# A change to a kernel

A Trainium2 kernel in raw Bass. Each change is traced through the code before it is run; then its result is given, and at the end why.

## The inputs

The reference program's inputs, by name, type and shape:

~~~text
L0_attn_x: float32 [2, 1024, 256]
L0_attn_Wq: float32 [2048, 256]
L0_attn_Wk: float32 [512, 256]
L0_attn_Wv: float32 [512, 256]
L0_attn_Wo: float32 [256, 2048]
L0_ffn_w_gate: float32 [256, 1024]
L0_ffn_w_up: float32 [256, 1024]
L0_ffn_w_down: float32 [1024, 256]
L0_c: float32 [2, 256]
L0_wmod: float32 [256, 1536]
L1_attn_Wk: float32 [256, 256]
L1_attn_Wv: float32 [256, 256]
L1_attn_Wo: float32 [256, 256]
L1_attn_ln_gamma: float32 [256]
L1_attn_ln_beta: float32 [256]
L1_ffn_gate_w: float32 [256, 8]
L1_ffn_w1: float32 [8, 256, 128]
L1_ffn_b1: float32 [8, 128]
L1_ffn_w2: float32 [8, 128, 256]
L1_ffn_b2: float32 [8, 256]
L1_ffn_shared_w1: float32 [256, 256]
L1_ffn_shared_b1: float32 [256]
L1_ffn_shared_w2: float32 [256, 256]
L1_ffn_shared_b2: float32 [256]
L1_c: float32 [2, 256]
L1_wmod: float32 [256, 1536]
~~~

## The kernel

This version passes the check below. Parts that the changes do not touch are left out, as marked.

~~~python
from contextlib import ExitStack
import numpy as np
import concourse.bass as bass
from concourse import mybir
F32 = mybir.dt.float32
F32R = mybir.dt.float32r
BF16 = mybir.dt.bfloat16
U32 = mybir.dt.uint32
ALU = mybir.AluOpType
ACT = mybir.ActivationFunctionType
AX = mybir.AxisListType
P = 128
B, S, D = 2, 1024, 256
KD = D // P
NC = S // P
NT = B * NC
LN_EPS = 1e-5
H, KVH, HD = 16, 4, 128
REP = H // KVH
GW = REP * HD
QKV = (H + 2 * KVH) * HD
DEN_EPS = 1e-6
VW = HD + 1
FI = 1024
NM = FI // P
TH = 16
TD = D // TH
MB = 16
NMB = P // MB
INV_N = 2.0 / (MB * TD)
E, EH = 8, 128
GT = 4
NG = NT // GT
WCH = 512
SA, CA, GA, SB_, CB, GB = range(6)
def at(c, b, per, k):
    return c * (2 * per) + (per * b + k)
def nth(b, n):
    return n * B + (b + 1 - B)
# ... lines 40 to 42 left out
class Program:
    def __init__(self, nc, a, out, keep):
        self.nc, self.a, self.out, self.keep = nc, a, out, keep
    def sem(self, name):
        return self.keep.enter_context(self.nc.semaphore(name))
    def run(self):
        nc = self.nc
        def sb(name, shape, dt=F32):
            return self.keep.enter_context(nc.sbuf_tensor(name, shape, dt))
        self.x = sb("x_sb", [P, NT, D])
        self.ident = sb("ident", [P, P])
        self.mod_t = sb("mod_t", [P, 2, 6 * KD, B])
# ... lines 55 to 57 left out
        self.w_hi, self.w_lo = sb("w_hi", [P, KD, QKV], F32R), sb("w_lo", [P, KD, QKV], F32R)
# ... lines 59 to 65 left out
        self.w_ready = self.sem("w_ready")
# ... lines 67 to 75 left out
    def load_chunk(self, sp, n, src, width=WCH):
# ... lines 77 to 79 left out
    def chunk_high(self, engine, n, col, width=WCH):
# ... lines 81 to 98 left out
        mod_t, gate_b, s = self.mod_t, self.gate_b, sems
# ... lines 100 to 121 left out
                    dve.tensor_scalar(v, v, 1.0, None, ALU.add).then_inc(s["mod_done"], 1)
# ... lines 123 to 168 left out
            pool.tensor_tensor(veps[:, 0, b:b + 1], mv[:, 0, b, 1:2], self.eps[:], ALU.add).then_inc(s["x_veps"], 1)
            pool.wait_ge(s["x_veps"], nth(b, n))
            pool.tensor_tensor(rstd[:, 0, b:b + 1], veps[:, 0, b:b + 1], self.half[:], ALU.pow).then_inc(s["x_rstd"], 1)
# ... lines 172 to 178 left out
    def attention_phase(self):
        nc, a = self.nc, self.a
        x, ident, mod_t, gate_b, half, eps = self.x, self.ident, self.mod_t, self.gate_b, self.half, self.eps
        NW = QKV // WCH
        RI = 1 + KVH
        with ExitStack() as ctx:
            def sb(name, shape, dt=F32):
                return ctx.enter_context(nc.sbuf_tensor(name, shape, dt))
            def ps(name, shape, dt=F32):
                return ctx.enter_context(nc.psum_tensor(name, shape, dt))
# ... lines 189 to 201 left out
            t1, t2 = sb("rope_cos", [P, 2, GW]), sb("rope_sin", [P, 2, GW])
# ... lines 203 to 213 left out
            turn = ps("turn", [P, 2, 512])
# ... lines 215 to 282 left out
                def add_rope(item, parity, drained, first=False):
                    pool.wait_ge(s["proj_free"], drained)
                    if not first:
                        pool.wait_ge(s["feat_done"], item - 1)
                    pool.tensor_tensor(y[:, parity], t1[:, parity], t2[:, parity], ALU.add).then_inc(s["y_done"], 1)
# ... lines 288 to 306 left out
                def drain_norm(n, parity, bank, b):
                    act.wait_ge(s["turn_full"], n + 1)
                    for k in range(KD):
                        i = act.activation(h[:, parity, k, :], turn[:, bank, k * P:(k + 1) * P], ACT.Identity,
                                           bias=mod_t[:, 0, SA * KD + k, b:b + 1], scale=mod_t[:, 0, CA * KD + k, b:b + 1])
                    i.then_inc(s["turn_free"], 1)
# ... lines 313 to 319 left out
                act.wait_ge(msem["mod_done"], 1)
# ... lines 321 to 365 left out
                def split(n, parity, drained):
                    dve.wait_ge(s["turn_free"], drained)
                    dve.tensor_copy(h_hi[:, parity], h[:, parity]).then_inc(s["hi_done"], 1)
                    dve.wait_ge(s["hi_done"], n)
                    dve.tensor_tensor(h_lo[:, parity], h[:, parity], h_hi[:, parity].bitcast(F32),
                                      ALU.subtract).then_inc(s["hl_done"], 1)
# ... lines 372 to 385 left out
                def keep_v(parity, bank, n):
                    dve.wait_ge(s["proj_full"], n + 1)
                    dve.tensor_copy(v[:, parity, :, 0:HD], proj[:, bank, :].rearrange("p (g d) -> p g d", d=HD)
                                    ).then_inc(s["proj_free"], 1)
# ... lines 390 to 510 left out
                    dve.tensor_tensor(xt, xt, dx[:], ALU.add).then_inc(s["x_done"], 1)
# ... lines 512 to 515 left out
            def _(pe):
# ... lines 517 to 520 left out
                def norm_turn(n, parity, bank, norms):
                    pe.wait_ge(s["xn_done"], norms)
                    pe.wait_ge(s["turn_free"], n + 1)
                    for k in range(KD):
                        t = pe.transpose(turn[:, bank, k * P:(k + 1) * P], xn[:, parity, k * P:(k + 1) * P], ident[:])
                    t.then_inc(s["turn_full"], 1)
                def project(parity, j, bank, n):
                    pe.wait_ge(s["proj_free"], n + 1)
                    cols = slice(j * 512, (j + 1) * 512)
                    passes = [(h_hi, w_hi), (h_hi, w_lo), (h_lo, w_hi)]
                    for i, (hh, ww) in enumerate(passes):
                        for k in range(KD):
                            mm = pe.matmul(proj[:, bank, :], hh[:, parity, k, :], ww[:, k, cols],
                                           start=(i == 0 and k == 0), stop=(i == 2 and k == KD - 1))
                    mm.then_inc(s["proj_full"], 1)
# ... lines 536 to 548 left out
                def step(c, b, nxt, norm_on):
# ... lines 550 to 566 left out
                    def numerators(g):
                        pe.wait_ge(s["score_free"], 2 + at(c, b, KVH, g + 1))
                        pe.wait_ge(s["num_free"], at(c, b, KVH + 1, g + 1))
                        for r in range(REP):
                            dst = num[:, r // 2, (r % 2) * VW:(r % 2 + 1) * VW]
                            pe.matmul(dst, am[:, g % 2, r * P:(r + 1) * P], v[:, b, g, :], start=True, stop=False)
                            mm = pe.matmul(dst, q_t[:, g, r * P:(r + 1) * P], state[:, b, g, :], start=False, stop=True)
# ... lines 574 to 605 left out
                    for g in range(KVH):
                        mm = pe.matmul(num[:, g // 2, (g % 2) * VW:(g % 2 + 1) * VW], feat[:, b, 0, g * P:(g + 1) * P],
# ... lines 608 to 617 left out
                    for i in range(H):
                        mm = pe.matmul(proj[:, b, 0:D], o_t[:, i, :], wo[:, i, :],
                                       start=(i == 0), stop=(i == H - 1))
                    mm.then_inc(s["proj_full"], 1)
                walk(pe, step)
    def ffn_phase(self):
        nc, a = self.nc, self.a
        x, ident, mod_t, gate_b = self.x, self.ident, self.mod_t, self.gate_b
        TOK = GT * P
        NQ = NM // 4
        self.small_in = self.sem("scan_small_in")
        self.scan_small = [self.keep.enter_context(nc.sbuf_tensor(n, shape, F32)) for n, shape in (
            ("t_cos", [P, NC, TD // 2]), ("t_sin", [P, NC, TD]), ("t_wo", [P, KD, D]), ("ln_gamma", [P, KD]),
            ("ln_beta", [P, KD]))]
        self.t_stats, self.t_mv, self.t_veps, self.t_rstd, self.t_xn, self.blocks, self.ident_n, self.rows_of = [
# ... lines 633 to 639 stand in the diff
            def ps(name, shape, dt=F32):
                return ctx.enter_context(nc.psum_tensor(name, shape, dt))
            w_hi, w_lo = self.w_hi, self.w_lo
            wmod = sb("f_wmod", [P, KD, 6 * D])
            wd = sb("wd_sb", [P, NM, D])
            xn = self.g_xn
            h = sb("f_h", [P, KD, TOK])
            h_hi, h_lo = sb("f_h_hi", [P, 2, KD, TOK], F32R), sb("f_h_lo", [P, 2, KD, TOK], F32R)
            sg = sb("silu_gate", [P, 2, TOK])
            hid = sb("hidden", [P, 2, NM, TOK])
            mag = sb("magnitude", [P, NM, TOK])
            beats = sb("beats", [P, 6, TOK], BF16)
            wins = sb("wins", [P, 4, TOK], BF16)
            part = sb("wins_part", [P, 4, TOK], BF16)
            dx = sb("f_dx", [P, 2, D])
            turn = ps("f_turn", [P, 2, 512])
            gate, up = ps("gate_ps2", [P, 2, 512]), ps("up_ps", [P, 2, 512])
            rows = ps("f_rows", [P, 2, 512])
            s = self.ffn_s
# ... lines 659 to 664 stand in the diff
                scratch[:, 0:2 * B * D].rearrange("p (i d) -> p i d", i=2),
                scratch[:, 2 * B * D:4 * B * D].rearrange("p (i d) -> p i d", i=2))
            WKV = self.wkv_col = 2 * FI
            NCH = QKV // WCH + 2 * FI // WCH
            self.chunks = NCH + 1
            self.stage_for(ctx, "f_stage", NCH, 1)
            block = ctx.enter_context(nc.Block())
            @block.sync
            def _(sp):
                sp.dma_start(wd[:], a["wd"].rearrange("(m p) n -> p m n", p=P)).then_inc(s["wd_in"], 16)
                sp.dma_start(wmod[:], a["wmod"][1].rearrange("(k p) n -> p k n", p=P)).then_inc(s["wmod_in"], 16)
                self.load_chunk(sp, NCH, a["wkv1"])
                cos, sin, wo, ln_g, ln_b = self.scan_small
                sp.dma_start(cos[:], a["cos1"].rearrange("(c p) d -> p c d", p=P)).then_inc(self.small_in, 16)
                sp.dma_start(sin[:], a["sin1"].rearrange("(c p) d -> p c d", p=P)).then_inc(self.small_in, 16)
                sp.dma_start(wo[:], a["wo1"].rearrange("(k p) n -> p k n", p=P)).then_inc(self.small_in, 16)
# ... lines 681 to 686 stand in the diff
                blocks, rows_of = self.blocks, self.rows_of
                rstd_of(pool, 1)
                pool.memset(blocks[:], INV_N).then_inc(const_step, 1)
                pool.memset(rows_of[:], 1.0).then_inc(const_step, 1)
                pool.memset(self.ident_n[:], 0.0).then_inc(const_step, 1)
                pool.wait_ge(const_step, 3)
                n = 3
                for base, sign in ((0, 1), (MB - 1, -1)):
                    for dst, pattern in ((blocks[:].rearrange("p (h e) -> p h e", e=TD), [[-sign * TD, P // TD], [0, TD]]),
                                         (rows_of[:], [[-sign * MB, NMB]])):
                        pool.affine_select(out=dst, in_=dst, compare_op=ALU.is_ge, fill=0.0, base=base,
                                           pattern=pattern, channel_multiplier=sign).then_inc(const_step, 1)
                    n += 2
# ... lines 700 to 717 stand in the diff
                def drain_norm(g):
                    b = g * GT // NC
                    for k in range(KD):
                        act.wait_ge(s["turn_full"], KD * g + k + 1)
                        if g:
                            act.wait_ge(s["hl_done"], g)
                        act.activation(h[:, k, :], turn[:, k, :], ACT.Identity,
                                       bias=mod_t[:, 0, SB_ * KD + k, b:b + 1],
                                       scale=mod_t[:, 0, CB * KD + k, b:b + 1]).then_inc(s["h_done"], 1)
                def magnitude(g, m):
                    n = g * NM + m
                    act.wait_ge(s["hid_done"], n + 1)
# ... lines 730 to 732 left out
                drain_norm(0)
                for g in range(NG):
                    for m in range(NM):
                        n = g * NM + m
                        act.wait_ge(s["gate_full"], n + 1)
                        if n >= 2:
                            act.wait_ge(s["hid_done"], n - 1)
                        act.activation(sg[:, n % 2], gate[:, n % 2, :], ACT.Silu).then_inc(s["silu_done"], 1)
                        if n:
                            magnitude((n - 1) // NM, (n - 1) % NM)
# ... lines 743 to 749 stand in the diff
                    dve.wait_ge(s["h_done"], KD * (g + 1))
                    dve.tensor_copy(h_hi[:, g % 2], h[:]).then_inc(s["hi_done"], 1)
                    dve.wait_ge(s["hi_done"], g + 1)
                    dve.tensor_tensor(h_lo[:, g % 2], h[:], h_hi[:, g % 2].bitcast(F32), ALU.subtract
                                      ).then_inc(s["hl_done"], 1)
                def pick(g, q):
                    m0 = 4 * q
                    pairs = [(0, 1), (0, 2), (0, 3), (1, 2), (1, 3), (2, 3)]
                    c = {pr: beats[:, i] for i, pr in enumerate(pairs)}
# ... lines 759 to 779 left out
                    for i, bound, o in tests:
                        def keep(i=i, bound=bound, o=o):
# ... lines 782 to 800 left out
                for g in range(NG):
                    for m in range(NM):
# ... lines 803 to 807 left out
                        dve.tensor_tensor(hid[:, g % 2, m], up[:, n % 2, :], sg[:, n % 2], ALU.mult
                                          ).then_inc(s["hid_done"], 1)
                        if m % 4 == 0 and n:
                            ops = pick((n - 4) // NM, (n - 4) % NM // 4)
# ... lines 812 to 814 left out
                        if g == 2 and m == 3:
                            self.split_chunk(dve, NCH, WKV)
                        norms_at, split_at, centre_at = (2, 3, 3) if g == 0 else (4, 5, 6)
                        if m == norms_at and g + 2 < NG:
                            norms(dve, g + 2)
                        if m == split_at and g + 1 < NG:
                            split(g + 1)
                        if m == centre_at and g + 2 < NG:
# ... lines 823 to 841 stand in the diff
            @block.tensor
            def _(pe):
                def norm_turn(g):
                    pe.wait_ge(s["xn_done"], GT * (g + 1))
                    for k in range(KD):
                        if g:
                            pe.wait_ge(s["h_done"], KD * (g - 1) + k + 1)
                        for i in range(GT):
                            t = pe.transpose(turn[:, k, i * P:(i + 1) * P], xn[:, i, k * P:(k + 1) * P], ident[:])
                        t.then_inc(s["turn_full"], 1)
                def hidden(g, m):
                    n = g * NM + m
                    for dst, off, full, used in ((gate, 0, "gate_full", "silu_done"), (up, FI, "up_full", "hid_done")):
# ... lines 855 to 857 left out
                        for i, (ww, hh) in enumerate([(w_hi, h_hi), (w_lo, h_hi), (w_hi, h_lo)]):
                            for k in range(KD):
                                mm = pe.matmul(dst[:, n % 2, :], ww[:, k, cols], hh[:, g % 2, k, :],
                                               start=(i == 0 and k == 0), stop=(i == 2 and k == KD - 1))
                        mm.then_inc(s[full], 1)
                def down(g, i, ms=range(NM)):
# ... lines 864 to 867 left out
                    for m in ms:
                        mm = pe.matmul(rows[:, n % 2, 0:D], hid[:, g % 2, m, i * P:(i + 1) * P], wd[:, m, :],
                                       start=(m == 0), stop=(m == NM - 1))
                    if ms[-1] == NM - 1:
                        mm.then_inc(s["rows_full"], 1)
                norm_turn(0)
                for g in range(NG):
                    pe.wait_ge(s["hl_done"], g + 1)
                    for m in range(NM):
                        hidden(g, m)
                        if m == 1 and g + 1 < NG:
                            norm_turn(g + 1)
                        if m >= NM - GT and g:
                            pe.wait_ge(s["wd_in"], 16)
                            down(g - 1, m - (NM - GT))
                pe.wait_ge(s["wmod_in"], 16)
# ... lines 884 to 891 stand in the diff
                    down(NG - 1, i, range(NM // 2, NM))
                for i in range(2, GT):
                    down(NG - 1, i)
    def scan_phase(self):
        nc, a = self.nc, self.a
        x, ident, mod_t, gate_b, half, eps = self.x, self.ident, self.mod_t, self.gate_b, self.half, self.eps
        NH = E + 2
        self.moe_s = self.group_sems("m_", "const_made logit_full logit_kept top_step gate_step ratio_done gates_done "
                                     "gturn_full gturn_done hid_full act_done shared_full shared_kept expert_full "
                                     "acc_step dx_done x_done out_done")
        self.e_h, self.e_h_hi, self.e_h_lo = [
            self.keep.enter_context(nc.sbuf_tensor(n, shape, dt)) for n, shape, dt in (
                ("m_h", [P, KD, GT * P], F32), ("m_h_hi", [P, 2, KD, GT * P], F32R), ("m_h_lo", [P, 2, KD, GT * P], F32R))]
        self.moe_in = self.sem("moe_in")
        self.moe_small = [self.keep.enter_context(nc.sbuf_tensor(n, shape, F32)) for n, shape in (
            ("w2_sb", [P, NH, D]), ("b1_sb", [P, NH]), ("b2_sb", [P, D]), ("gate_w_sb", [P, KD, E]))]
        with ExitStack() as ctx:
            def sb(name, shape, dt=F32):
                return ctx.enter_context(nc.sbuf_tensor(name, shape, dt))
            def ps(name, shape, dt=F32):
                return ctx.enter_context(nc.psum_tensor(name, shape, dt))
            w_cols = slice(self.wkv_col, self.wkv_col + 2 * D)
            w_hi, w_lo = self.w_hi[:, :, w_cols], self.w_lo[:, :, w_cols]
            cos, sin, wo, ln_g, ln_b = self.scan_small
            NCH = self.chunks
            blocks, ident_n = self.blocks, self.ident_n
            stats, mv, veps, rstd = self.t_stats, self.t_mv, self.t_veps, self.t_rstd
            U = B * KD
            UP = P // U
            xn, zn = self.t_xn, sb("t_zn", [P, B, D])
# ... lines 922 to 928 stand in the diff
            w = sb("t_w", [P, U, P])
            zs = sb("t_z", [P, B, D])
            o_t = sb("t_o", [P, B, KD, P])
            dx = sb("t_dx", [P, B, D])
# ... lines 933 to 939 stand in the diff
            self.stage_for(ctx, "t_stage", NCH, 3)
            x_norm, x_aggregate, x_rstd_of, x_centre = self.scan_norm_ops()
            x_stat, xn_done = self.scan_s["x_stat"], self.scan_s["xn_done"]
            e_s = self.moe_s
# ... lines 944 to 958 stand in the diff
            def flat(ap):
                return ap.rearrange("p o d -> p (o d)")
            def unit(b, k, rows=MB):
                return slice(UP * (b * KD + k), UP * (b * KD + k) + rows)
            @block.sync
# ... lines 964 to 972 stand in the diff
                    sp.wait_ge(kv_out[b], 16 * (c + 1))
                    for k in range(KD):
                        src = kv_dram[q, b].rearrange("(n s) (k d) -> k s n d", n=NMB, k=KD)[k]
                        sp.dma_start(kv_r[unit(b, k), q].rearrange("s n u e -> s n (u e)"), src).then_inc(kv_in[b], 16)
                def u_rows_out(c):
                    q = c % 2
                    sp.wait_ge(u_done, (c + 1) * NMB)
                    for b in range(B):
                        for k in range(KD):
                            dst = u_dram[q, b].rearrange("(n s) (k d) -> k s n d", n=NMB, k=KD)[k]
                            sp.dma_start(dst, u_r[unit(b, k), q]).then_inc(u_out[b], 16)
                def u_rows_back(c):
                    for b in range(B):
                        if c >= 2:
                            sp.wait_ge(z_kept, nth(b, c - 1))
                        sp.wait_ge(u_out[b], 16 * KD * (c + 1))
                        sp.dma_start(u_tok[:, c % 2, b], u_dram[c % 2, b]).then_inc(u_in[b], 16)
                def last_rows(n):
                    c = NC - 1
                    sp.wait_ge(u_done, c * NMB + n + 1)
                    for b in range(B):
                        for k in range(KD):
                            sp.dma_start(u_tok[n * MB:(n + 1) * MB, c % 2, b, k * P:(k + 1) * P], u_r[unit(b, k), c % 2, n]
                                         ).then_inc(last_in[b], 16)
                sp.wait_ge(zeroed, 1)
                for b in range(B):
                    kv_rows(0, b)
# ... lines 1000 to 1006 stand in the diff
                        u_rows_out(c - 1)
                        if c + 1 < NC:
                            u_rows_back(c - 1)
                    if c + 1 < NC:
                        for b in range(B):
# ... lines 1012 to 1014 left out
                    if c in (1, 2, 3):
                        i = c - 1
                        wide = min(WCH, NH * P - i * WCH)
                        self.load_chunk(sp, NCH + i, a["w1"][:, i * WCH:i * WCH + wide], wide)
                sp.wait_ge(z_kept, nth(1, NC - 2))
                for n in range(NMB):
                    last_rows(n)
                    if n == 1:
# ... lines 1023 to 1029 stand in the diff
                    pool.tensor_tensor(h_lo[:, b], h[:, b], h_hi[:, b].bitcast(F32), ALU.subtract).then_inc(hl_done, 1)
                def keep_z(c, b):
                    if c + 1 < NC:
                        pool.wait_ge(u_in[b], 16 * (c + 1))
                    else:
                        pool.wait_ge(last_in[b], 16 * KD * NMB)
                    if c:
                        pool.wait_ge(zn_done, nth(b, c))
                    pool.tensor_tensor(zs[:, b].rearrange("p (k e) -> p k e", k=KD), kv[:, c % 2, b, :, 1],
                                       u_tok[:, c % 2, b].rearrange("p (k e) -> p k e", k=KD), ALU.subtract).then_inc(z_kept, 1)
                def z_rstd_of(c, b):
                    pool.wait_ge(z_aggr, nth(b, c + 1))
                    pool.tensor_tensor(veps[:, 1, b:b + 1], mv[:, 1, b, 1:2], eps[:], ALU.add).then_inc(zv_done, 1)
                    pool.wait_ge(zv_done, nth(b, c + 1))
                    pool.tensor_tensor(rstd[:, 1, b:b + 1], veps[:, 1, b:b + 1], half[:], ALU.pow).then_inc(z_rstd, 1)
                def add_rope(c, b):
                    pool.wait_ge(rope_done, nth(b, c + 1))
                    if c >= 2:
                        pool.wait_ge(k_turned, nth(b, c - 1))
                        pool.wait_ge(kv_out[b], 16 * (c - 1))
                    pool.tensor_tensor(kv[:, c % 2, b, :, 0], t1[:, b].rearrange("p (k e) -> p k e", k=KD),
                                       t2[:, b].rearrange("p (k e) -> p k e", k=KD), ALU.add).then_inc(kr_done, 1)
                def add_rows(c, b):
                    pool.wait_ge(dx_done, nth(b, c + 1))
# ... lines 1054 to 1067 stand in the diff
                        for b in range(B):
                            x_rstd_of(pool, b, c + 3)
                    if nxt:
                        add_rope(c + 1, 0)
                    if prev:
                        for b in range(B):
                            keep_z(c - 1, b)
                    if nxt:
                        add_rope(c + 1, 1)
# ... lines 1077 to 1103 left out
            def _(act):
                def drain_norm(c, b):
                    act.wait_ge(xn_turned, nth(b, c + 1))
                    if c:
                        act.wait_ge(hl_done, nth(b, c))
                    for k in range(KD):
                        i = act.activation(h[:, b, k], kv_ps[:, b, k * P:(k + 1) * P], ACT.Identity,
                                           bias=mod_t[:, 1, SA * KD + k, b:b + 1], scale=mod_t[:, 1, CA * KD + k, b:b + 1])
                    i.then_inc(h_done, 1)
                def high(c, b):
                    act.wait_ge(h_done, nth(b, c + 1))
                    if c:
                        act.wait_ge(proj_full, nth(b, c))
                    act.activation(h_hi[:, b], h[:, b], ACT.Copy).then_inc(hi_done, 1)
                def drain_out(c, b):
                    act.wait_ge(zn_turned, c + 1)
                    if c:
                        act.wait_ge(rows_full, nth(b, c))
                    for k in range(KD):
                        i = act.activation(o_t[:, b, k], turn[:, b * D + k * P:b * D + (k + 1) * P], ACT.Identity,
                                           bias=ln_b[:, k:k + 1], scale=ln_g[:, k:k + 1])
                    i.then_inc(o_done, 1)
                def keep_v(c, b):
                    act.wait_ge(rope_done, nth(b, c + 1))
                    if c >= 2:
                        act.wait_ge(z_kept, nth(b, c - 1))
                    act.activation(kv[:, c % 2, b, :, 1], kv_ps[:, b, D:2 * D].rearrange("p (k e) -> p k e", k=KD), ACT.Copy
                                   ).then_inc(v_kept, 1)
                def keep_k(c, b):
                    act.wait_ge(k_turned, nth(b, c + 1))
                    if c >= 2:
# ... lines 1135 to 1145 stand in the diff
                    drain_norm(1, b)
                    high(1, b)
                for c in range(NC):
                    nxt, ahead = c + 1 < NC, c + 2 < NC
                    if c >= 2:
                        for b in range(B):
                            drain_out(c - 2, b)
                    if nxt:
                        for b in range(B):
                            keep_v(c + 1, b)
                        for b in range(B):
                            keep_k(c + 1, b)
                    if ahead:
                        for b in range(B):
                            drain_norm(c + 2, b)
                            high(c + 2, b)
# ... lines 1162 to 1172 left out
            def _(dve):
# ... lines 1174 to 1203 left out
                def rope_cos(c, b):
                    dve.wait_ge(proj_full, nth(b, c + 1))
                    if c:
                        dve.wait_ge(kr_done, nth(b, c))
                    hd = TD // 2
                    cc = flat(cos[:, bass.ds(c, 1), :]).unsqueeze(1).broadcast_to([P, 2 * TH, hd])
                    dve.tensor_tensor(t1[:, b].rearrange("p (g d) -> p g d", d=hd),
                                      kv_ps[:, b, 0:D].rearrange("p (g d) -> p g d", d=hd), cc, ALU.mult)
                def rope_sin(c, b):
                    hd = TD // 2
                    ss = sin[:, bass.ds(c, 1), :].rearrange("p o (u d) -> p (o u) d", u=2).unsqueeze(1)
                    dve.tensor_tensor(t2[:, b].rearrange("p (g u d) -> p g u d", u=2, d=hd),
                                      kv_ps[:, b, 0:D].rearrange("p (g u d) -> p g u d", u=2, d=hd)[:, :, ::-1, :],
                                      ss.broadcast_to([P, TH, 2, hd]), ALU.mult).then_inc(rope_done, 1)
                def e_norm(i):
                    dve.wait_ge(x_done, nth(0, i + 1))
# ... lines 1220 to 1223 left out
                def e_centre(i):
                    dve.wait_ge(e_s["rstd_done"], 1)
                    dve.tensor_scalar(self.g_xn[:, i, :], x[:, i, :], self.g_mv[:, i, 0:1], self.g_rstd[:, i:i + 1],
                                      ALU.subtract, ALU.mult).then_inc(e_s["xn_done"], 1)
                for b in range(B):
                    x_norm(dve, 1, b)
                dve.wait_ge(x_stat, nth(1, 2))
# ... lines 1231 to 1243 stand in the diff
                        if n == 0 and ahead:
                            x_norm(dve, c + 2, 0)
                        if n == 1 and ahead:
                            dve.wait_ge(x_stat, nth(1, c + 3))
                            for b in range(B):
                                x_aggregate(dve, b)
                        if n == 2 and nxt:
                            rope_sin(c + 1, 0)
                        if n == 3 and nxt:
                            rope_cos(c + 1, 1)
# ... lines 1254 to 1309 left out
            def _(pe):
                def norm_turn(c):
                    for b in range(B):
                        pe.wait_ge(xn_done, nth(b, c + 1))
                        if c >= 1:
                            pe.wait_ge(kt_done, nth(b, c))
                        for k in range(KD):
                            t = pe.transpose(kv_ps[:, b, k * P:(k + 1) * P], xn[:, b, k * P:(k + 1) * P], ident[:])
                        t.then_inc(xn_turned, 1)
# ... lines 1319 to 1332 left out
                def project(c, b, i):
                    hh, ww = [(h_hi, w_hi), (h_hi, w_lo), (h_lo, w_hi)][i]
                    if i == 0:
                        pe.wait_ge(hi_done, nth(b, c + 1))
                    if i == 2:
                        pe.wait_ge(hl_done, nth(b, c + 1))
                    for k in range(KD):
                        mm = pe.matmul(kv_ps[:, b, :], hh[:, b, k], ww[:, k, :],
                                       start=(i == 0 and k == 0), stop=(i == 2 and k == KD - 1))
                    if i == 2:
                        mm.then_inc(proj_full, 1)
                def out_rows(c, b, k):
                    if k == 0:
                        pe.wait_ge(o_done, nth(1, c + 1))
                    mm = pe.matmul(turn[:, b * D:(b + 1) * D], o_t[:, b, k], wo[:, k, :], start=(k == 0), stop=(k == KD - 1))
                    if k == KD - 1:
                        mm.then_inc(rows_full, 1)
                def values(c, n):
                    pe.wait_ge(w_done, c * NMB + n + 1)
                    if n == 0:
                        pe.wait_ge(kt_done, nth(1, c + 1))
                        if c == 0:
                            pe.wait_ge(zeroed, 2)
                    for j in range(U):
                        col = j * P + n * MB
                        mm = pe.matmul(z_ps[UP * j:UP * (j + 1), 0:P], k_t[:, c % 2, col:col + UP], w[:, j],
                                       start=True, stop=True)
                    mm.then_inc(z_full, 1)
                def gradient(c, n):
                    pe.wait_ge(u_done, c * NMB + n + 1)
                    if n == 0:
                        for b in range(B):
                            pe.wait_ge(kv_in[b], 16 * KD * (c + 1))
                    for j in range(U):
                        rows = slice(UP * j, UP * j + MB)
# ... lines 1368 to 1388 stand in the diff
                def idle_w(times):
                    for _ in range(times):
                        pe.matmul(z_ps[:, P:2 * P], ident[:], blocks[:], start=True, stop=True)
                for c in range(NC):
                    prev, nxt, ahead = c > 0, c + 1 < NC, c + 2 < NC
                    def beside_u(n):
                        long = n < 3 and nxt or n in (3, 4) and c >= 2
                        if n < 3 and nxt:
                            project(c + 1, n // 2, (0, 2, 1)[n])
# ... lines 1398 to 1446 left out
    def drain_group_norm(self, act, g, turn):
        s, b = self.moe_s, g * GT // NC
        for k in range(KD):
# ... lines 1450 to 1453 left out
            act.activation(self.e_h[:, k, :], turn[:, k, :], ACT.Identity,
                           bias=self.mod_t[:, 1, SB_ * KD + k, b:b + 1],
                           scale=self.mod_t[:, 1, CB * KD + k, b:b + 1]).then_inc(s["h_done"], 1)
    def split_group(self, dve, g):
        s, h_hi = self.moe_s, self.e_h_hi[:, g % 2]
        dve.wait_ge(s["h_done"], KD * (g + 1))
        dve.tensor_copy(h_hi, self.e_h[:]).then_inc(s["hi_done"], 1)
# ... lines 1461 to 1463 left out
    def moe_phase(self):
        nc = self.nc
        x, ident, gate_b = self.x, self.ident, self.gate_b
        TOK = GT * P
        NH = E + 2
        out = self.out.rearrange("b (c p) d -> p (b c) d", p=P)
        with ExitStack() as ctx:
            def sb(name, shape, dt=F32):
                return ctx.enter_context(nc.sbuf_tensor(name, shape, dt))
            def ps(name, shape, dt=F32):
                return ctx.enter_context(nc.psum_tensor(name, shape, dt))
            w_hi, w_lo = self.w_hi, self.w_lo
            w2, b1, b2, gw = self.moe_small
            h, h_hi, h_lo = self.e_h, self.e_h_hi, self.e_h_lo
# ... lines 1478 to 1489 left out
            turn = ps("m_turn", [P, 2, 512])
# ... lines 1491 to 1498 left out
            def _(sp):
# ... lines 1500 to 1504 left out
            def _(pool):
# ... lines 1506 to 1513 left out
                    pool.tensor_tensor(x[:, n, :], x[:, n, :], dx[:, n % 2], ALU.add).then_inc(s["x_done"], 1)
# ... lines 1515 to 1525 left out
            def _(act):
# ... lines 1527 to 1552 left out
            def _(dve):
# ... lines 1554 to 1695 left out
    sin = np.sin(angle)
# ... lines 1697 to 1701 left out
    cos, sin = rope_tables(S, HD)
# ... lines 1703 to 1730 left out
~~~

## The check

Each version is built for the chip and then run in the instruction-level simulator with its race detector on. The run must end, and the outputs must be finite and agree with the reference within bounds. A version can fail by a data race, a semaphore race, a deadlock, NaN or inf, wrong values, a read of memory that it has not written, or a refusal by the build. The simulator fills memory that was never written with NaN and refuses most reads of bytes that still belong to an earlier tile.

## Change 1, to the kernel above

~~~diff
--- before.py
+++ after.py
@@ -633,7 +633,11 @@
             self.keep.enter_context(nc.sbuf_tensor(n, shape, F32)) for n, shape in (
                 ("t_stats", [P, 2, B, 6]), ("t_mv", [P, 2, B, 2]), ("t_veps", [P, 2, B]), ("t_rstd", [P, 2, B]),
                 ("t_xn", [P, B, D]), ("head_blocks", [P, P]), ("ident_n", [P, P]), ("rows_of", [P, NMB]))]
-        self.scan_s = {n: self.sem("t_" + n) for n in "x_stat x_aggr x_veps x_rstd xn_done const_step".split()}
+        self.t_kv = self.keep.enter_context(nc.sbuf_tensor("t_kv", [P, 2, B, KD, 2, P], F32))
+        self.kv_dram = nc.dram_tensor("kv_scratch", (2, B, P, KD * 2 * P), F32, kind="Internal").ap()
+        self.scan_s = {n: self.sem("t_" + n) for n in
+                       "x_stat x_aggr x_veps x_rstd xn_done const_step xn_turned h_done hi_done hl_done proj_full "
+                       "rope_done v_kept kr_done kv_out0 kv_out1".split()}
         with ExitStack() as ctx:
             def sb(name, shape, dt=F32):
                 return ctx.enter_context(nc.sbuf_tensor(name, shape, dt))
@@ -659,6 +663,13 @@
             norms, rstd_of, centre = self.group_norm(s)
             scan_norm, scan_aggregate, scan_rstd, scan_centre = self.scan_norm_ops()
             msem = self.modulation_sems(1)
+            t = self.scan_s
+            t_h = h[:, 0, :].rearrange("p (b k t) -> p b k t", b=B, k=KD)
+            t_hi = h_hi[:, 0, 0, :].rearrange("p (b k t) -> p b k t", b=B, k=KD)
+            t_lo = h_lo[:, 0, 0, :].rearrange("p (b k t) -> p b k t", b=B, k=KD)
+            t_t1 = sg[:, 0].rearrange("p (b d) -> p b d", b=B)
+            t_t2 = sg[:, 1].rearrange("p (b d) -> p b d", b=B)
+            kv = self.t_kv
             scratch = hid[:].rearrange("p i m t -> p (i m t)")
             pe_vectors, pe_gates, dve_vectors, dve_gates, act_gates = self.modulation(
                 1, wmod, self.scond, self.wide, msem, turn[:, 0, :], up[:],
@@ -681,6 +692,11 @@
                 with nc.allow_non_contiguous_dma(reason="two vectors of 256"):
                     sp.dma_start(ln_g[:], a["ln_g"].rearrange("(k p) -> p k", p=P)).then_inc(self.small_in, 16)
                     sp.dma_start(ln_b[:], a["ln_b"].rearrange("(k p) -> p k", p=P)).then_inc(self.small_in, 16)
+                for b in range(B):
+                    sp.wait_ge(t["kr_done"], b + 1)
+                    sp.wait_ge(t["v_kept"], b + 1)
+                    sp.dma_start(self.kv_dram[0, b], kv[:, 0, b].rearrange("p k u e -> p (k u e)")
+                                 ).then_inc(t[f"kv_out{b}"], 16)
             @block.gpsimd
             def _(pool):
                 const_step = self.scan_s["const_step"]
@@ -700,18 +716,27 @@
                     pool.wait_ge(const_step, n)
                 pool.affine_select(out=self.ident_n[:], in_=self.ident_n[:], compare_op=ALU.not_equal, fill=1.0 / INV_N,
                                    base=0, pattern=[[-1, P]], channel_multiplier=1).then_inc(const_step, 1)
-                def add_rows(g):
-                    for i in range(GT):
+                def add_rows(g, rows=range(GT)):
+                    for i in rows:
                         n = g * GT + i
                         pool.wait_ge(s["dx_done"], n + 1)
                         pool.tensor_tensor(x[:, n, :], x[:, n, :], dx[:, n % 2], ALU.add).then_inc(s["x_done"], 1)
-                for g in range(NG):
+                for g in range(NG - 1):
                     if g + 2 < NG:
                         rstd_of(pool, g + 2)
                     if g:
                         add_rows(g - 1)
+                add_rows(NG - 2, range(GT - 1))
                 for b in range(B):
                     scan_rstd(pool, b, 1)
+                add_rows(NG - 2, range(GT - 1, GT))
+                for b in range(B):
+                    pool.wait_ge(t["hi_done"], b + 1)
+                    pool.tensor_tensor(t_lo[:, b], t_h[:, b], t_hi[:, b].bitcast(F32), ALU.subtract).then_inc(t["hl_done"], 1)
+                for b in range(B):
+                    pool.wait_ge(t["rope_done"], b + 1)
+                    pool.tensor_tensor(kv[:, 0, b, :, 0], t_t1[:, b].rearrange("p (k e) -> p k e", k=KD),
+                                       t_t2[:, b].rearrange("p (k e) -> p k e", k=KD), ALU.add).then_inc(t["kr_done"], 1)
                 add_rows(NG - 1)
             @block.scalar
             def _(act):
@@ -743,7 +768,21 @@
                         if m == 2 and g + 1 < NG:
                             drain_norm(g + 1)
                 magnitude(NG - 1, NM - 1)
+                act.wait_ge(msem["mod_done"], 1)
+                for b in range(B):
+                    act.wait_ge(t["xn_turned"], B)
+                    for k in range(KD):
+                        i = act.activation(t_h[:, b, k], turn[:, 1, b * D + k * P:b * D + (k + 1) * P], ACT.Identity,
+                                           bias=mod_t[:, 1, SA * KD + k, b:b + 1], scale=mod_t[:, 1, CA * KD + k, b:b + 1])
+                    i.then_inc(t["h_done"], 1)
+                    act.wait_ge(t["h_done"], b + 1)
+                    act.activation(t_hi[:, b], t_h[:, b], ACT.Copy).then_inc(t["hi_done"], 1)
                 act_gates(act)
+                for b in range(B):
+                    act.wait_ge(t["proj_full"], b + 1)
+                    act.wait_ge(t["rope_done"], b + 1)
+                    act.activation(kv[:, 0, b, :, 1], gate[:, b, D:2 * D].rearrange("p (k e) -> p k e", k=KD), ACT.Copy
+                                   ).then_inc(t["v_kept"], 1)
             @block.vector
             def _(dve):
                 def split(g):
@@ -823,19 +862,34 @@
                             centre(dve, g + 2)
                         if m >= NM - GT and g:
                             out_rows(g - 1, m - (NM - GT))
+                        if g == NG - 1 and m == NM - 2:
+                            dve.wait_ge(s["x_done"], NC + 1)
+                            for b in range(B):
+                                scan_norm(dve, 0, b)
+                            dve.wait_ge(self.scan_s["x_stat"], nth(1, 1))
+                            for b in range(B):
+                                scan_aggregate(dve, b)
+                for b in range(B):
+                    scan_centre(dve, 0, b, 1)
                 dve.wait_ge(msem["mod_full"], 2)
                 dve_vectors(dve, SA, GA, 1)
                 dve_vectors(dve, SB_, GB, 2)
                 for o in pick(NG - 1, NQ - 1):
                     o()
-                dve.wait_ge(s["x_done"], NC + 1)
-                for b in range(B):
-                    scan_norm(dve, 0, b)
-                dve.wait_ge(self.scan_s["x_stat"], nth(1, 1))
-                for b in range(B):
-                    scan_aggregate(dve, b)
-                for b in range(B):
-                    scan_centre(dve, 0, b, 1)
+                cos, sin = self.scan_small[0], self.scan_small[1]
+                hd = TD // 2
+                dve.wait_ge(self.small_in, 16 * 5)
+                for b in range(B):
+                    dve.wait_ge(t["proj_full"], b + 1)
+                    if not b:
+                        dve.wait_ge(s["hid_done"], NG * NM)
+                    dve.tensor_tensor(t_t1[:, b].rearrange("p (g d) -> p g d", d=hd),
+                                      gate[:, b, 0:D].rearrange("p (g d) -> p g d", d=hd),
+                                      cos[:, 0].unsqueeze(1).broadcast_to([P, 2 * TH, hd]), ALU.mult)
+                    dve.tensor_tensor(t_t2[:, b].rearrange("p (g u d) -> p g u d", u=2, d=hd),
+                                      gate[:, b, 0:D].rearrange("p (g u d) -> p g u d", u=2, d=hd)[:, :, ::-1, :],
+                                      sin[:, 0].rearrange("p (u d) -> p u d", u=2).unsqueeze(1)
+                                      .broadcast_to([P, TH, 2, hd]), ALU.mult).then_inc(t["rope_done"], 1)
                 dve_gates(dve)
                 for i in range(GT):
                     out_rows(NG - 1, i)
@@ -884,8 +938,23 @@
                 pe.wait_ge(s["h_done"], KD * NG)
                 pe_vectors(pe, SA, GA, True)
                 pe_vectors(pe, SB_, GB, False)
+                for b in range(B):
+                    pe.wait_ge(t["xn_done"], b + 1)
+                    for k in range(KD):
+                        i = pe.transpose(turn[:, 1, b * D + k * P:b * D + (k + 1) * P],
+                                         self.t_xn[:, b, k * P:(k + 1) * P], ident[:])
+                    i.then_inc(t["xn_turned"], 1)
                 pe.wait_ge(s["hid_done"], NG * NM)
                 pe_gates(pe)
+                for b in range(B):
+                    pe.wait_ge(t["hi_done"], b + 1)
+                    pe.wait_ge(t["hl_done"], b + 1)
+                    pe.wait_ge(self.w_ready, NCH + 1)
+                    for i, (hh, ww) in enumerate([(t_hi, w_hi), (t_hi, w_lo), (t_lo, w_hi)]):
+                        for k in range(KD):
+                            mm = pe.matmul(gate[:, b, :], hh[:, b, k], ww[:, k, WKV:WKV + 2 * D],
+                                           start=(i == 0 and k == 0), stop=(i == 2 and k == KD - 1))
+                    mm.then_inc(t["proj_full"], 1)
                 for i in range(2):
                     down(NG - 1, i, range(NM // 2))
                 for i in range(2):
@@ -922,7 +991,7 @@
             h = sb("t_h", [P, B, KD, P])
             h_hi, h_lo = sb("t_h_hi", [P, B, KD, P], F32R), sb("t_h_lo", [P, B, KD, P], F32R)
             t1, t2 = sb("t_rope_cos", [P, B, D]), sb("t_rope_sin", [P, B, D])
-            kv = sb("t_kv", [P, 2, B, KD, 2, P])
+            kv = self.t_kv
             k_t = sb("k_turned", [P, 2, U * P + MB])
             kv_r, u_r = sb("kv_rows", [P, 2, NMB, 2, P]), sb("u_rows", [P, 2, NMB, P])
             u_tok = sb("t_u", [P, 2, B, D])
@@ -933,7 +1002,7 @@
             kv_ps = ps("kv_ps", [P, B, 512])
             turn, z_ps = ps("t_turn", [P, 512]), ps("z_ps", [P, 512])
             g_ps = ps("g_ps", [P, U, 512])
-            kv_dram = nc.dram_tensor("kv_scratch", (2, B, P, KD * 2 * P), F32, kind="Internal").ap()
+            kv_dram = self.kv_dram
             u_dram = nc.dram_tensor("u_scratch", (2, B, P, D), F32, kind="Internal").ap()
             def sems(name):
                 return self.sem("t_" + name)
@@ -944,15 +1013,16 @@
             _, e_rstd, _ = self.group_norm(e_s)
             zeroed = sems("zeroed")
             z_full, u_done, g_full, w_done = sems("z_full"), sems("u_done"), sems("g_full"), sems("w_done")
-            z_kept, v_kept, kt_done = sems("z_kept"), sems("v_kept"), sems("kt_done")
+            z_kept, v_kept, kt_done = sems("z_kept"), self.scan_s["v_kept"], sems("kt_done")
             z_stat, z_aggr, z_rstd, zn_done = sems("z_stat"), sems("z_aggr"), sems("z_rstd"), sems("zn_done")
             zv_done = sems("z_veps")
-            xn_turned, zn_turned, k_turned = sems("xn_turned"), sems("zn_turned"), sems("k_turned")
-            h_done, hi_done, hl_done, o_done = sems("h_done"), sems("hi_done"), sems("hl_done"), sems("o_done")
-            proj_full, rope_done, kr_done = sems("proj_full"), sems("rope_done"), sems("kr_done")
+            zn_turned, k_turned, o_done = sems("zn_turned"), sems("k_turned"), sems("o_done")
+            xn_turned, h_done, hi_done, hl_done, proj_full, rope_done, kr_done = [
+                self.scan_s[n] for n in "xn_turned h_done hi_done hl_done proj_full rope_done kr_done".split()]
+            kv_out = [self.scan_s[f"kv_out{b}"] for b in range(B)]
             rows_full, dx_done, x_done = sems("rows_full"), sems("dx_done"), sems("x_done")
-            kv_out, kv_in, u_out, u_in, last_in = [[sems(f"{name}{b}") for b in range(B)] for name in
-                                                   ("kv_out", "kv_in", "u_out", "u_in", "last_in")]
+            kv_in, u_out, u_in, last_in = [[sems(f"{name}{b}") for b in range(B)] for name in
+                                           ("kv_in", "u_out", "u_in", "last_in")]
             block = ctx.enter_context(nc.Block())
             def tile(c, b):
                 return bass.ds(c + b * NC, 1)
@@ -964,9 +1034,10 @@
             def _(sp):
                 def kv_rows(c, b):
                     q = c % 2
-                    sp.wait_ge(kr_done, nth(b, c + 1))
-                    sp.wait_ge(v_kept, nth(b, c + 1))
-                    sp.dma_start(kv_dram[q, b], kv[:, q, b].rearrange("p k u e -> p (k u e)")).then_inc(kv_out[b], 16)
+                    if c:
+                        sp.wait_ge(kr_done, nth(b, c + 1))
+                        sp.wait_ge(v_kept, nth(b, c + 1))
+                        sp.dma_start(kv_dram[q, b], kv[:, q, b].rearrange("p k u e -> p (k u e)")).then_inc(kv_out[b], 16)
                     if c >= 2:
                         sp.wait_ge(g_full, 1 + (c - 1) * NMB)
                         sp.wait_ge(u_done, (c - 1) * NMB)
@@ -1000,7 +1071,7 @@
                 w2, b1, b2, gw = self.moe_small
                 sp.dma_start(gw[:], a["gw"].rearrange("(k p) n -> p k n", p=P)).then_inc(self.moe_in, 16)
                 sp.dma_start(b1[:], a["b1"]).then_inc(self.moe_in, 16)
-                sp.wait_ge(zeroed, 3)
+                sp.wait_ge(zeroed, 4)
                 sp.dma_start(b2[0:E + 1, :], a["b2"]).then_inc(self.moe_in, 16)
                 for c in range(NC):
                     if c:
@@ -1023,7 +1094,7 @@
                         u_rows_back(NC - 2)
             @block.gpsimd
             def _(pool):
-                pool.memset(kv_r[:], 0.0).then_inc(zeroed, 1)
+                pool.memset(kv_r[:, 0, :, 1], 0.0).then_inc(zeroed, 1)
                 pool.memset(k_t[:, :, U * P:U * P + MB], 0.0).then_inc(zeroed, 1)
                 def low(c, b):
                     pool.wait_ge(hi_done, nth(b, c + 1))
@@ -1054,14 +1125,11 @@
                     xt = flat(x[:, tile(c, b), :])
                     pool.tensor_tensor(xt, xt, dx[:, b], ALU.add).then_inc(x_done, 1)
                 for b in range(B):
-                    low(0, b)
-                for b in range(B):
                     x_rstd_of(pool, b, 2)
-                for b in range(B):
-                    add_rope(0, b)
+                pool.memset(kv_r[:, 1, :, 1], 0.0).then_inc(zeroed, 1)
+                for b in range(B):
+                    low(1, b)
                 pool.memset(self.moe_small[2][:], 0.0).then_inc(zeroed, 1)
-                for b in range(B):
-                    low(1, b)
                 for c in range(NC):
                     prev, nxt, ahead = c > 0, c + 1 < NC, c + 2 < NC
                     if ahead:
@@ -1135,11 +1203,6 @@
                         act.wait_ge(z_full, (c - 1) * NMB)
                     act.activation(k_t[:, c % 2, b * D:(b + 1) * D], kv_ps[:, b, 0:D], ACT.Copy).then_inc(kt_done, 1)
                 act.wait_ge(self.small_in, 16 * 5)
-                for b in range(B):
-                    drain_norm(0, b)
-                    high(0, b)
-                for b in range(B):
-                    keep_v(0, b)
                 for b in range(B):
                     keep_k(0, b)
                 for b in range(B):
@@ -1231,13 +1294,8 @@
                 for b in range(B):
                     x_aggregate(dve, b)
                 new_w(0)
-                dve.wait_ge(xn_turned, nth(1, 1))
                 for b in range(B):
                     x_centre(dve, 1, b, 2)
-                dve.wait_ge(self.small_in, 16 * 5)
-                for b in range(B):
-                    rope_cos(0, b)
-                    rope_sin(0, b)
                 for c in range(NC):
                     prev, nxt, ahead = c > 0, c + 1 < NC, c + 2 < NC
                     def beside_g(n):
@@ -1368,21 +1426,18 @@
                         mm = pe.matmul(g_ps[:, j, 0:P], kv_r[rows, c % 2, n, 0], u_r[rows, c % 2, n],
                                        start=False, stop=False, skip_group_check=True)
                     mm.then_inc(g_full, 1)
+                def keep_warm(times):
+                    for _ in range(times):
+                        pe.matmul(z_ps[:], ident[:], wo[:].rearrange("p k d -> p (k d)"), start=True, stop=True)
                 for j in range(U):
                     mm = pe.matmul(g_ps[:, j, 0:P], ident[:], ident_n[:], start=True, stop=False, skip_group_check=True)
                 mm.then_inc(g_full, 1)
-                norm_turn(0)
-                for b in range(B):
-                    for i in range(3):
-                        project(0, b, i)
                 for b in range(B):
                     k_turn(0, b)
                 pe.wait_ge(self.small_in, 16 * 5)
+                keep_warm(2)
                 norm_turn(1)
-                def keep_warm(times):
-                    for _ in range(times):
-                        pe.matmul(z_ps[:], ident[:], wo[:].rearrange("p k d -> p (k d)"), start=True, stop=True)
-                keep_warm(4)
+                keep_warm(1)
                 def idle_u(times):
                     for _ in range(times):
                         pe.matmul(g_ps[:, 3, P:2 * P], ident[:], blocks[:], start=False, stop=False, skip_group_check=True)
~~~

### Trace

Step 1. Inventory, in diff order.
- Setup: `t_kv` (8192 bytes per partition), `kv_scratch` and ten more semaphores move to `ffn_phase`, in `keep`.
- Views: `t_h` on `h[:,0]`; `t_hi`/`t_lo` on slot 0, k 0 of `f_h_hi`/`f_h_lo`; `t_t1`/`t_t2` on `sg[:,0]`/`sg[:,1]`.
- FFN SP: stores kv chunk 0 to DRAM, incrementing `kv_out{b}`.
- FFN Pool: `add_rows` is split around `scan_rstd`; low split and rope add for chunk 0.
- FFN ACT: drains `turn[:,1]`, forms `t_hi`, later keeps V from `gate`.
- FFN DVE: scan norm moves to g=3, m=6; rope reads `gate`.
- FFN PE: transposes into `turn[:,1]`, projects into `gate[:,b]`.
- - Scan: kv, `kv_dram` and semaphores come from `self`; `kv_rows(0)` loses its store; `zeroed` counts to 4; `kv_r` memsets shrink and `low(1)` moves; chunk 0 work goes from Pool, ACT, DVE and PE; `keep_warm` is moved and shortened.

Step 2. Pool order against DVE, with NG=4, GT=4. Pool runs g=0,1,2, so `rstd_of` for groups 2 and 3 and `add_rows(0)`, `add_rows(1)`. Then rows 8, 9, 10 need `dx_done` 9, 10, 11. DVE at g=3 calls `out_rows(2, m-4)` before the new block, so m=6 has delivered 11. Its `wait_ge(s["x_done"], NC + 1)` is 9, met by row 8, and the scan reads tiles 0 and 8. `scan_rstd` waits on the aggregates from m=6, then row 11 needs `dx_done` 12 from m=7. Could DVE at m=7 need Pool past `scan_rstd`? A two-slot `dx` needs only row 9 gone for row 11, and row 9 precedes it. No cycle.

Step 3. PE against DVE. `scan_centre` stands before `mod_full`, while PE waits `xn_done` b+1 after both `pe_vectors`. DVE's wait needs only those `pe_vectors`, and PE's wait needs only Pool's rstd. Both proceed.

Step 4. Does PE overwrite `turn[:,1]` under ACT? Its last FFN use is `drain_norm(3)`, k=1. PE has waited `h_done >= KD * NG` = 8. The modulation is given `turn[:,0,:]`, another bank. ACT waits `xn_turned` 2 even for b=0, so PE is finished with the bank before ACT reads it.

Step 5. Does ACT overwrite `h[:,0]` while DVE's split(3) reads it? PE waited `hl_done >= 4` before hidden(3,·), and PE matmuls start and complete in program order. So `xn_turned` carries split(3) and all PE reads of slot 0 by group 2. The same chain protects `t_hi`, and `hi_done` carries it on to Pool's `t_lo`. Sizes: 512 = 2·2·128. ACT waits on `h_done` b+1 before reading its own output, and `mod_done` 1 covers the scale.

Step 6. `sg` reuse. Silu n=31 writes `sg[:,1]`; the multiply that consumes it raises `hid_done` to 32. DVE waits 32 before the first rope write. Sines follow on the same queue. `magnitude`'s body is left out, but it waits on `hid_done`, not on a silu count. Pool reads both views after `rope_done` b+1. No later FFN silu exists.

Step 7. `gate` banks. PE has waited `hid_done` 32, which implies both last silu reads of `gate` completed. It writes `gate[:,0]`, increments, then `gate[:,1]`, one bank each. DVE reads bank b after `proj_full` b+1. ACT reads the upper half of the same bank; could it collide with DVE? `act.wait_ge(t["rope_done"], b + 1)` stands before it, so the two readers are serial. The Trainium skill's PSUM page counts even two readers of one bank and quadrant as a collision, so that wait is necessary, and it is present. `down` writes only `rows`.

Step 8. A cycle through gates? Order on PE: `pe_gates`, then projection. DVE: rope before `dve_gates`. ACT: `hi_done` before `act_gates`. Projection needs `hi_done`, `hl_done` and `w_ready` 11 (NCH=6+4=10). The chunk is split at g=2, m=3. Unless `pe_gates` awaits `dve_gates`, nothing closes a loop; its body is left out. `up` has two banks for the gates, handed over only after `hid_done` 32.

Step 9. Operands. cos[:,0] is [P,8], broadcast to [P,32,8]; sin[:,0] becomes [P,1,2,8], broadcast to [P,16,2,8]. Each gives 256 elements. Pool touches SBUF only. Columns 2048..2559 lie in QKV=3072. `small_in` 80 covers five DMAs. The local `t` inside `norm_turn` is its own scope and does not hide the dictionary.

Step 10. Cross-phase counts. After FFN: `xn_turned`, `h_done`, `hi_done`, `hl_done`, `proj_full`, `rope_done`, `v_kept`, `kr_done` are 2, each `kv_out` 16. In scan, c=1 `drain_norm` waits `hl_done` nth(b,1)=b+1, `high` waits `proj_full` b+1, `rope_cos(1)` waits `kr_done` b+1: met. `kv_rows(0)` waits `kv_out` 16 before reading DRAM. For c=2, `add_rope` waits `kv_out` 16; at c=7 it waits 96, six stores. The numbering matches.

Step 11. Removed waits. DVE's `xn_turned` wait guarded `t_xn`; FFN DVE waited `proj_full` 2, produced by PE after those transposes. DVE's `small_in` wait also occurred in FFN. PE `k_turn(0)` reads persistent kv; its lines are left out, but its producers have counted.

Step 12. `kv_r` memsets. Only u=1 is now cleared. Does anything read u=0 on rows 16..31 of a unit? `gradient` reads `kv_r[rows, c % 2, n, 0]` with 16 rows, all DMA-written. The v side is cleared in both slots. The DVE reader of `kv_r` is left out. Slot 1 is cleared at count 3; SP waits 4 before the c loop that fetches chunk 1. `b2` is cleared at 4. PE's wait for 2 still means `k_t`.

Step 13. Can `zeroed` 4 hang, now behind `low(1)`? That needs ACT `high(1)`, `norm_turn(1)`, `x_centre(1)` and `keep_k(0)`. The printed part of that chain rests on Pool's rstd and PE's `k_turn(0)`, none of it on SP's c loop. `keep_warm(2)` writes `z_ps` before any `values`, after `small_in`.

Step 14. Space. FFN gains 8192 bytes per partition, and the big listed tensors come to roughly 200 KB before unseen ones (`wide`, `scond`, stage). MoE also keeps the kv tensor. The exact total cannot be formed from the printed lines; this is a residual risk, not a found fault.

Step 15. Weighing. No printed line shows an unordered pair, cycle or unwritten read. The riskiest new access is the shared read of `gate[:,b]`, closed by ACT's `rope_done` wait; next is the reuse of `h`, closed by `hl_done` through `xn_turned`. The residual doubts are FFN space and the unseen `kv_r` reader. The forecast is a pass.

Verdict before the run: it passes the check (chance of passing: 80 in 100).

### Result

The version passed the check. It also gave the right result on a Trainium2 chip.

## Why change 1 passed

A near version failed with a data race:

~~~text
PsumBankConflict: PSUM bank conflict (core 0): Activation READ(f_turn) and the earlier PE WRITE(f_turn) both use PSUM bank 1, partitions 0-31, and nothing orders them: the earlier instruction is PE instruction #2636 and engine Activation is only synchronized with PE instructions through #2634.
Prior Instruction I-6823 :  PE Matmult out=[dt.float32@f_turn_set+896:[[1024, 128], [1, 128]]] in=[dt.float32@ident_set:[[128, 128], [1, 128]], dt.float32@t_xn_set+384:[[512, 128], [1, 128]]] start_tensor_calc=True stop_tensor_calc=True is_transpose=True tile_size=(128, 128) tile_position=(0, 0)  update:S[t_xn_turned]++1
[cut]
~~~

From that version to this one:

~~~diff
--- before.py
+++ after.py
@@ -771,5 +771,5 @@
                 act.wait_ge(msem["mod_done"], 1)
                 for b in range(B):
-                    act.wait_ge(t["xn_turned"], b + 1)
+                    act.wait_ge(t["xn_turned"], B)
                     for k in range(KD):
                         i = act.activation(t_h[:, b, k], turn[:, 1, b * D + k * P:b * D + (k + 1) * P], ACT.Identity,
~~~

The easiest place to break is `turn[:, 1]`. Both batches' transposes land in this one bank: b=0 in columns 0 to 255, b=1 in 256 to 511. ACT drains it with `act.activation(t_h[:, b, k], turn[:, 1, ...])`. The columns are disjoint, but the PSUM page's rule is bank × quadrant, not address, so ACT may not read for b=0 while PE writes for b=1. The line `act.wait_ge(t["xn_turned"], B)` stands inside the loop, so even b=0 waits for 2, which comes only with the last transpose.

The near version had `act.wait_ge(t["xn_turned"], b + 1)`. For b=0 that is 1, met by the b=0 transposes. The message shows it: ACT is synchronized with PE through #2634, likely the b=0, k=1 transpose, while nothing orders the read after #2636, which writes `f_turn_set+896`. That is 512 + 256 + 128: bank 1, b=1, k=1, and the instruction carries the second `S[t_xn_turned]++1`. The read is likely the b=0 drain.

The PSUM page says that such a TensorE write against a ScalarE read raises `PSUM_COLLISION` and gives the reader mostly wrong data. The near version on a chip: not run.

The other shared bank, `gate[:, b]`, has two readers. ACT's `rope_done` wait puts them in series.

The trace in hindsight. The forecast was right. Step 4 decided it: "ACT waits `xn_turned` 2 even for b=0" is exactly the line by which the near version differs. Step 15 ranked the `gate[:,b]` read higher, but the bank that failed in the near run was already closed. Steps 8 (`pe_gates`), 11 (`k_turn`), 12 (the DVE reader of `kv_r`), 13 (part of the chain) and 14 (space) rested on left-out lines. The pass settles their doubts for the checker: the build found room, nothing hung, and no unwritten `kv_r` bytes reached a result. The chip run gave the right result too.

To carry over. When a change puts several items' TensorE outputs into one PSUM bank and quadrant and another engine drains them item by item, check that each drain waits for the last write to that bank and quadrant, or that the writes after it wait for that drain, even where the columns are disjoint.
